# A change to a kernel

A Trainium2 kernel in Tile for eight cores. Each change is traced through the code before it is run; then its result is given, and at the end why.

## The inputs

From the reference program:

~~~python
kernel_name = 'mk_adaln_d1_jaxref_r8_e18a4b'
~~~

The reference program's inputs, by name, type and shape, before any split over the cores:

~~~text
L0_attn_x: bfloat16 [2, 1024, 256]
L0_attn_Wq: bfloat16 [256, 256]
L0_attn_Wk: bfloat16 [256, 256]
L0_attn_Wv: bfloat16 [256, 256]
L0_attn_Wg1: bfloat16 [256, 16]
L0_attn_Wg2: bfloat16 [16, 256]
L0_attn_bg2: bfloat16 [256]
L0_attn_Wgate: bfloat16 [256, 256]
L0_attn_norm_w: bfloat16 [16]
L0_attn_Wo: bfloat16 [256, 256]
L0_ffn_gate_w: bfloat16 [8, 256]
L0_ffn_expert_fc1: bfloat16 [8, 176, 256]
L0_ffn_expert_fc2: bfloat16 [8, 176, 256]
L0_ffn_expert_proj: bfloat16 [8, 256, 176]
L0_ffn_shared_fc1: bfloat16 [704, 256]
L0_ffn_shared_fc2: bfloat16 [704, 256]
L0_ffn_shared_proj: bfloat16 [256, 704]
L0_ffn_shared_gate_w: bfloat16 [1, 256]
L0_c: bfloat16 [2, 256]
L0_wmod: bfloat16 [256, 1536]
~~~

## The kernel

This version passes the check below. Parts that the changes do not touch are left out, as marked.

~~~python
import numpy as np
from concourse import bass, mybir
from concourse.kernels.custom_comms.operand import get_peer_info
from concourse.libnrt import PhysicalAddress, logical_to_physical_core_id
AF = mybir.ActivationFunctionType
ALU = mybir.AluOpType
AX = mybir.AxisListType
BF = mybir.dt.bfloat16
F32 = mybir.dt.float32
GROUPS = [list(range(8))]
EPS = 1e-5
C_ID = 0
C_U = 128
C_X0 = 256
C_X1 = 264
C_SU = 272
C_S1 = 400
C_BK = 528
C_RP = 656
C_CM = 784
C_ME = 848
C_N = 850
# ... lines 23 to 44 left out
def input_shard_spec():
    e = ("core_a", "core_b", "hbm")
    return {
        "L0_attn_x": ("core_a", ("core_b", "hbm"), None),
        "L0_c": ("core_a", None),
        "L0_ffn_expert_fc1": (e, None, None),
        "L0_ffn_expert_fc2": (e, None, None),
        "L0_ffn_expert_proj": (e, None, None),
    }
def _to_root(logical, node):
    def address(k):
        return PhysicalAddress.from_phys(logical_to_physical_core_id(k, node), node_id=node)
    return get_peer_info(address(logical), address(logical - logical % 8))
def kernel(tc, ins, outs):
# ... lines 59 to 63 left out
    V, S, T, G = nc.vector, nc.scalar, nc.tensor, nc.gpsimd
    ET = mybir.EngineType
    with tc.sbuf_pool(name="sb", bufs=1) as sb, tc.psum_pool(name="ps", bufs=6) as pp, \
            tc.psum_pool(name="pso", bufs=1) as po, tc.sbuf_pool(name="wk", bufs=4) as wk, \
            tc.tile_pool(name="dram", bufs=1, space=bass.MemoryType.DRAM) as dp, \
            tc.manual_schedule(engines={ET.PE, ET.Activation, ET.DVE, ET.Pool, ET.SP}):
        def ps(shape, name, dt=F32):
            return pp.tile(shape, dt, name=name, tag="ps")
        def sbt(shape, name, dt=BF):
            return sb.tile(shape, dt, name=name)
        mine = [sbt([128, 768], f"mine{i}") for i in range(2)]
        W = [sbt([128, 8, 768], f"W{i}") for i in range(2)]
        st = sbt([128, 66], "st", F32)
        ST = sbt([128, 8, 66], "ST", F32)
        yt = [sbt([128, 256], "y0"), sbt([128, 128], "y1a"), sbt([128, 128], "y1b")]
        YT = [sbt([128, 8, 256], f"Y{t}") for t in range(2)]
        with tc.collective(replica_groups=GROUPS, shared_outs=[W[0][:], W[1][:], ST[:], YT[0][:], YT[1][:]], sems=6) as cc:
            D = nc.sync
# ... lines 82 to 89 left out
            def wload(key, name, eng=D):
                t = sbt([128, 2, 256], name)
                eng.dma_start(out=t[:], in_=ins[key].rearrange("(k p) n -> p k n", p=128))
                return t
# ... lines 94 to 155 left out
            PD = po.tile([128, 512], F32, name="PD", tag="O0")
            def dummy(n, N=512, to=None):
                to = ps([128, 512], "PE") if to is None else to
                for _ in range(n):
                    T.matmul(to[:, 0:N], dm[:, 0:128], dm[:, 0:N], start=True, stop=True)
# ... lines 161 to 195 left out
            def modcol(b0, name):
                m = ps([128, 4], "pm")
                for j in range(4):
                    for k in range(2):
                        T.matmul(m[:, j:j + 1], wm[:, k, b0 + 128 * j:b0 + 128 * j + 128], sT[:, k:k + 1], start=(k == 0), stop=(k == 1))
                o = sbt([128, 4], name, F32)
                V.tensor_copy(out=o[:, 0:2], in_=m[:, 0:2])
                V.tensor_scalar(out=o[:, 2:4], in0=m[:, 2:4], scalar1=1.0, scalar2=None, op0=ALU.add)
                return o
# ... lines 205 to 224 left out
            xq = po.tile([128, 2, 256], BF, name="xq", tag="O1")
# ... lines 226 to 241 left out
            def ga_mm(i):
                gm = ps([128, 256], f"gm{i}")
                b0 = (512, 1280)[i]
                for k in range(2):
                    T.matmul(gm[:], sTb[:, k, :], wm[:, k, b0:b0 + 256], start=(k == 0), stop=(k == 1))
                return gm
            def ga_abs(i, gm):
                S.activation(ga_a[:, i, :], gm[:], AF.Abs, scale=2.0)
            def ga_mul(i, gm):
                V.tensor_scalar(out=ga_s[:, i, :], in0=gm[:], scalar1=0.0, scalar2=0.5, op0=ALU.is_ge, op1=ALU.subtract)
                V.scalar_tensor_tensor(out=gax[:, i, :], in0=ga_a[:, i, :], scalar=0.5, in1=ga_s[:, i, :], op0=ALU.max, op1=ALU.mult)
            kt = ps([128, 2, 256], "kt")
            for t in range(2):
                for k in range(2):
                    T.matmul(kt[:, t, :], hT[:, k, t * 128:t * 128 + 128], wk_[:, k, :], start=(k == 0), stop=(k == 1))
            vp = ps([128, 2, 256], "vp")
            for t in range(2):
                for k in range(2):
                    T.matmul(vp[:, t, :], hT[:, k, t * 128:t * 128 + 128], wv[:, k, :], start=(k == 0), stop=(k == 1))
            kT = po.tile([128, 2, 256], F32, name="kT", tag="O0")
# ... lines 262 to 264 left out
            gm0 = ga_mm(0)
            tA = ps([128, 768], "tA", BF)
            for i in range(2):
                for k in range(2):
                    T.transpose(tA[:, (2 * i + k) * 128:(2 * i + k) * 128 + 128], fA[:, i, k * 128:k * 128 + 128], idn)
            for k in range(2):
                T.transpose(tA[:, 512 + 128 * k:640 + 128 * k], pAB[:, k, 0:128], idn)
            for t in range(2):
                V.tensor_tensor(out=sp[:, t, :], in0=uu[:, t, :], in1=nz[t][:], op=ALU.max)
            S.copy(out=vt[:], in_=vp[:])
            for e in range(2):
                D.dma_start(out=Vd[64 * e:64 * e + 64], in_=vt[64 - 64 * e:128 - 64 * e])
            pid_s = nc.sync.partition_id()
            ga_abs(0, gm0)
            V.tensor_scalar(out=ga_s[:, 0, :], in0=gm0[:], scalar1=0.0, scalar2=0.5, op0=ALU.is_ge, op1=ALU.subtract)
            V.tensor_copy(out=mine[0][:], in_=tA[:])
            def v2(src, x):
                for e in range(2):
                    P = slice(64 * e, 64 * e + 64)
                    for t in range(2):
                        G.tensor_copy(out=V2[P, 2 * t + (e ^ x)].rearrange("p k (r q) -> p k r q", q=160)[:, :, :, 16 * e:16 * e + 16],
                                      in_=src[P, t].rearrange("p (k r e v) -> p k r e v", k=2, e=2, v=16)[:, :, :, e, :])
            v2(vt, 0)
            G.tensor_scalar(out=ga_a[:, 0, :], in0=ga_a[:, 0, :], scalar1=0.5, scalar2=None, op0=ALU.max)
            H = ps([128, 2, 256], "H")
            T.matmul(H[:, 0, :], ct[:, C_SU:C_SU + 128], sp[:, 0, :], start=True, stop=False)
            T.matmul(H[:, 0, :], ct[:, C_S1:C_S1 + 128], sp[:, 1, :], start=False, stop=True)
            T.matmul(H[:, 1, :], ct[:, C_SU:C_SU + 128], sp[:, 1, :], start=True, stop=True)
            gt = [ps([128, 264], f"gt{k}") for k in range(2)]
            Mp = ps([128, 68], "Mp")
            def gt_mm(k):
                for t in range(2):
                    T.matmul(gt[k][:, t * 128:t * 128 + 128], sp[:, t, k * 128:k * 128 + 128], ct[:, C_U:C_U + 128], start=True, stop=True)
                for t in range(2):
                    cx = C_X0 if t == 0 else C_X1
                    T.matmul(gt[k][:, 256:264], sp[:, t, k * 128:k * 128 + 128], ct[:, cx:cx + 8], start=(t == 0), stop=(t == 1))
            gt_mm(0)
            gt_mm(1)
            for k in range(2):
                for t in range(2):
                    T.matmul(Mp[:, 64 + k:65 + k], sp[:, t, k * 128:k * 128 + 128], ct[:, C_S1:C_S1 + 1], start=(t == 0), stop=(t == 1))
            T.matmul(Mp[:, 66:67], ct[0:16, C_RP:C_RP + 128], nw[:], start=True, stop=True)
            qT = po.tile([128, 2, 256], F32, name="qT", tag="O1")
            for m in range(2):
                for k in range(2):
                    T.matmul(qT[:, m, :], wq[:, k, m * 128:m * 128 + 128], hT[:, k, :], start=(k == 0), stop=(k == 1))
            tB = ps([128, 768], "tB", BF)
            for i in range(2):
                for k in range(2):
                    T.transpose(tB[:, (2 * i + k) * 128:(2 * i + k) * 128 + 128], fB[:, i, k * 128:k * 128 + 128], idn)
            for k in range(2):
                T.transpose(tB[:, 512 + 128 * k:640 + 128 * k], pAB[:, k, 128:256], idn)
            eH = sbt([128, 2, 256], "eH", F32)
            Ke = sbt([128, 2, 256], "Ke")
# ... lines 319 to 328 left out
            for k in range(2):
                S.activation(eN[:, k, :], gt[k][:, 0:256], AF.Exp, scale=-1.0)
            S.activation(st[:, 64:66], Mp[:, 64:66], AF.Exp)
            V.tensor_copy(out=nwf[:], in_=Mp[:, 66:67])
# ... lines 333 to 337 left out
            for k in range(2):
                S.activation(eG[:, k, :], gt[k][:], AF.Exp)
            S.copy(out=mine[1][:], in_=tB[:])
            V.tensor_tensor(out=Kh[:, 0, :], in0=kT[:, 0, :], in1=eN[:, 0, :], op=ALU.mult)
            V.tensor_tensor(out=Kh[:, 1, :], in0=kT[:, 1, :], in1=eN[:, 1, :], op=ALU.mult)
            V.tensor_tensor(out=st[:, 0:64].rearrange("p (k e v) -> p k e v", k=2, e=2), in0=Mp[:, 0:64].rearrange("p (k e v) -> p k e v", k=2, e=2),
                            in1=me[:].unsqueeze(1).unsqueeze(3).to_broadcast([128, 2, 2, 16]), op=ALU.mult)
            for e in range(2):
                V.tensor_scalar(out=Kz[:, :, :, e, :], in0=Kh[:].rearrange("p k (c l) -> p k c l", c=4), scalar1=me[:, e:e + 1], scalar2=None, op0=ALU.mult)
            fc = sbt([128, 6, 2, 2], "fc", F32)
            meb = me[:].unsqueeze(1).unsqueeze(1)
            for n0, c in ((0, 0), (3, 1), (5, 2)):
                G.tensor_tensor(out=fc[:, n0:n0 + 1], in0=eG[:, :, 256 + c:257 + c].rearrange("p k c -> p c k").unsqueeze(3).to_broadcast([128, 1, 2, 2]),
                                in1=meb.to_broadcast([128, 1, 2, 2]), op=ALU.mult)
            incS = cc.remote_dma_broadcast_einops(ST[:], st[:], remote_sem=cc.sems[1], repeat="R p f -> S p R f")
            incA = cc.remote_dma_broadcast_einops(W[0][:], mine[0][:], remote_sem=cc.sems[0], repeat="R p f -> S p R f")
            for n, p, c in ((1, 0, 1), (4, 3, 2), (2, 1, 2)):
                G.tensor_tensor(out=fc[:, n:n + 1], in0=fc[:, p:p + 1], in1=eG[:, :, 256 + c:257 + c].rearrange("p k c -> p c k").unsqueeze(3).to_broadcast([128, 1, 2, 2]), op=ALU.mult)
            v2(Vd, 1)
            kp = []
            for k in range(2):
                kp.append(ps([128, 2, 128], "kp", BF))
                for t in range(2):
                    T.transpose(kp[k][:, t, :], Kh[:, k, t * 128:t * 128 + 128], idn)
            KV1 = ps([128, 512], "KV1")
            m2p = KV1[:, 128:160]
            for j in range(4):
                for k in range(2):
                    T.matmul(m2p[:, j:j + 1], wm[:, k, 768 + 128 * j:896 + 128 * j], sT[:, k:k + 1], start=(k == 0), stop=(k == 1))
            for m in range(2):
                T.matmul(m2p[:, 4 + 9 * m:13 + 9 * m], gw[:, m * 128:m * 128 + 128], idn[0:9, 0:9], start=True, stop=True)
            gwm = sbt([128, 2, 9], "gwm", F32)
            m2 = sbt([128, 4], "m2", F32)
            V.tensor_tensor(out=Qh[:, 0, :], in0=qT[:, 0, :], in1=eG[:, 0, 0:256], op=ALU.mult)
            V.tensor_copy(out=m2[:, 0:2], in_=m2p[:, 0:2])
            V.tensor_scalar(out=m2[:, 2:4], in0=m2p[:, 2:4], scalar1=1.0, scalar2=None, op0=ALU.add)
            gwT = sbt([128, 2, 9], "gwT", F32)
            V.tensor_copy(out=gwT[:].rearrange("p k n -> p (k n)"), in_=m2p[:, 4:22])
            V.tensor_tensor(out=gwm[:], in0=gwT[:], in1=m2[:, 2:4].unsqueeze(2).to_broadcast([128, 2, 9]), op=ALU.mult)
            V.tensor_tensor(out=Qh[:, 1, :], in0=qT[:, 1, :], in1=eG[:, 1, 0:256], op=ALU.mult)
            Kt = sbt([128, 2, 256], "Kt")
            for k in range(2):
                S.copy(out=Kt[:, :, k * 128:k * 128 + 128], in_=kp[k][:])
            gp = ps([128, 2, 256], "gp")
            for m in range(2):
                for k in range(2):
                    T.matmul(gp[:, m, :], wgate[:, k, m * 128:m * 128 + 128], hT[:, k, :], start=(k == 0), stop=(k == 1))
            ge = sbt([128, 2, 256], "ge", F32)
            gb_ = sbt([128, 2, 256], "gb_")
            S.activation(ge[:], gp[:], AF.Relu, bias=c40[:])
            KV = [po.tile([128, 2, 2, 32], F32, name="KV0", tag="O0"), KV1[:, 0:128].rearrange("p (t k f) -> p t k f", t=2, k=2)]
            for cp in range(2):
                for t in range(2 - cp):
                    for k in range(2):
                        P = slice(64 * cp, 64 * cp + 64)
                        for r in range(4):
                            c0 = k * 128 + 32 * r
                            T.matmul(KV[cp][32 * r:32 * r + 32, t, k, :], Kt[P, t, c0:c0 + 32], vt[P, t, c0:c0 + 32], start=True, stop=True)
            dummy(2, N=256, to=KV1[:, 256:512])
            AT = [ps([128, 4, 2, 64], f"AT{r}") for r in range(4)]
            for k in range(2):
                for c in range(4):
                    for r in range(4):
                        T.matmul(AT[r][:, c, k, :], Kz[32 * r:32 * r + 32, k, c].rearrange("p e l -> p (e l)"),
                                 Qh[32 * r:32 * r + 32, k, 64 * c:64 * c + 64], start=True, stop=True)
            for j in (0, 2, 1):
                kv = KV[j % 2][:, j // 2].rearrange("p k (e v) -> p (k e) v", v=16)
                n0, m = (0, 3, 5)[j], 3 - j
                V.tensor_tensor(out=Sr[:, n0:n0 + m].rearrange("p c k (e v) -> p c (k e) v", v=16), in0=kv.unsqueeze(1).to_broadcast([128, m, 4, 16]),
                                in1=fc[:, n0:n0 + m].rearrange("p c k e -> p c (k e)").unsqueeze(3).to_broadcast([128, m, 4, 16]), op=ALU.mult)
            def split(dst, src):
                V.tensor_copy(out=dst[:, 0], in_=src)
                V.tensor_tensor(out=dst[:, 1], in0=src, in1=dst[:, 0], op=ALU.subtract)
            gwc = sbt([128, 2, 9], "gwc", F32)
            wgs = sbt([128, 2, 2, 9], "wgs")
            gws = sbt([128, 2, 2, 9], "gws")
            cm = ct[:, C_CM:C_CM + 64]
            Am = sbt([128, 4, 8, 64], "Am")
            Ae = sbt([128, 2, 8, 64], "Ae")
            cmb = cm.unsqueeze(1).to_broadcast([128, 8, 64])
            for r in (2, 3):
                S.copy(out=Ae[:, r - 2], in_=AT[r][:].rearrange("p c k l -> p (c k) l"))
            for r in (0, 1):
                V.tensor_tensor(out=Am[:, r], in0=AT[r][:].rearrange("p c k l -> p (c k) l"), in1=cmb, op=ALU.mult)
            for r in (2, 3):
                V.tensor_tensor(out=Am[:, r], in0=Ae[:, r - 2], in1=cmb, op=ALU.mult)
            S.activation(ge[:], ge[:], AF.Exp, scale=-1.0, bias=c40[:])
            S.activation(ge[:], ge[:], AF.Ln, bias=1.0)
            S.activation(gb_[:], ge[:], AF.Exp, scale=-1.0)
            gbr = sbt([128, 256], "gbr", F32)
            cc.wait_inc(cc.sems[1], incS, acquire=[ST[:]])
            G.tensor_copy(out=Tq[:, 1:4, :], in_=ST[:, bass.ds(gbase, 3), :])
            tq = sbt([128, 64], "tq", F32)
            for j in (2, 3):
                G.tensor_tensor(out=tq[:].rearrange("p (k f) -> p k f", k=2), in0=Tq[:, j - 1, 0:64].rearrange("p (k f) -> p k f", k=2),
                                in1=Tq[:, j, 64:66].unsqueeze(2).to_broadcast([128, 2, 32]), op=ALU.mult)
                G.tensor_tensor(out=Tq[:, j, 0:64], in0=Tq[:, j, 0:64], in1=tq[:], op=ALU.add)
            S0c = sbt([128, 4, 2, 32], "S0c")
            G.tensor_tensor(out=S0c[:], in0=Tq[:, bass.ds(gquart, 1), 0:64].rearrange("p o (k f) -> p o k f", k=2).to_broadcast([128, 4, 2, 32]),
                            in1=eG[:, :, 260:264].rearrange("p k c -> p c k").unsqueeze(3).to_broadcast([128, 4, 2, 32]), op=ALU.mult)
            wH = sbt([128, 320], "wH")
            wHr = sbt([64, 256], "wHr")
            wHp = sbt([128, 256], "wHp")
            uH = [sbt([128, 128], f"uh{t}") for t in range(2)]
            cb = [sbt([128, 128], f"cb{t}") for t in range(2)]
            G.tensor_tensor(out=gax[:, 0, :], in0=ga_a[:, 0, :], in1=ga_s[:, 0, :], op=ALU.mult)
            incB = cc.remote_dma_broadcast_einops(W[1][:], mine[1][:], remote_sem=cc.sems[2], repeat="R p f -> S p R f")
            wog = sbt([128, 2, 256], "wog")
            G.tensor_tensor(out=wog[:], in0=wo[:], in1=gax[:, 0:1, :].to_broadcast([128, 2, 256]), op=ALU.mult)
            G.memset(wH[:, 256:320], 0.0)
            for t in range(2):
                G.memset(cb[t][:], 0.0)
            G.memset(wHp[64:128], 0.0)
            for t in range(2):
                G.memset(uH[t][64:128], 0.0)
            O = [po.tile([128, 2, 128], F32, name=f"O{t}", tag=f"O{t}") for t in range(2)]
            def av(r):
                for c in range(4):
                    for k in range(2):
                        T.matmul(O[c % 2][:, k, 64 * (c // 2):64 * (c // 2) + 64], V2[:, c, k, 128 * r:128 * r + 128],
                                 Am[:, r, c * 2 + k, :], start=False, stop=False)
            def st_mm(L, c, start=False, stop=False):
                t, cp = c // 2, c % 2
                for k in range(2):
                    for r in range(4):
                        R = slice(32 * r, 32 * r + 32)
                        T.matmul(O[cp][R, k, 64 * t:64 * t + 64], L[R, k, :], Qh[R, k, 64 * c:64 * c + 64], start=(start and k == 0), stop=(stop and k == 1))
            for n, c in ((6, 0), (0, 1), (1, 2), (2, 3), (3, 2), (4, 3), (5, 3)):
                st_mm(Sr[:, n], c, start=(n in (6, 0)))
            av(0)
            gm1 = ga_mm(1)
            av(1)
            av(2)
            av(3)
            for c in range(4):
                st_mm(S0c[:, c], c, stop=(c >= 2))
            gc = KV1[:, 160:176]
            for k in range(2):
                T.matmul(gc[:, 0:9], onf[:], gwm[:, k, :], start=(k == 0), stop=(k == 1))
            gs = sbt([128, 2, 256], "gs")
            V.scalar_tensor_tensor(out=gs[:], in0=gp[:], scalar=nwf[:], in1=gb_[:], op0=ALU.mult, op1=ALU.mult)
            sq = sbt([128, 2, 2, 128], "sq")
            rr = sbt([128, 2, 2, 128], "rr", F32)
            rb = sbt([128, 2, 2, 128], "rb")
            og0 = sbt([128, 2, 2, 128], "og0")
            og = sbt([128, 2, 2, 128], "og")
            x1 = sbt([128, 2, 256], "x1", F32)
            xb = sbt([128, 2, 256], "xb")
            h2 = sbt([128, 2, 256], "h2")
            mv2 = sbt([128, 2, 2], "mv2", F32)
            rs2 = sbt([128, 2], "rs2", F32)
            krow = sbt([128, 9], "krow", F32)
            for t in range(2):
                S.activation(sq[:, t], O[t][:], AF.Square)
            def og0_mul(t):
                V.tensor_tensor(out=og0[:, t].rearrange("p k (u l) -> p k u l", u=2), in0=O[t][:].rearrange("p k (u l) -> p k u l", u=2),
                                in1=gs[:].rearrange("p k (u c l) -> p c k u l", u=2, c=2)[:, t], op=ALU.mult)
            ssl = []
            for t in range(2):
                og0_mul(t)
                ss = ps([128, 2, 128], "ss")
                ssl.append(ss)
                for k in range(2):
                    T.matmul(ss[:, k, :], ct[:, C_BK:C_BK + 128], sq[:, t, k, :], start=True, stop=True)
            for t in range(2):
                S.activation(rr[:, t], ssl[t][:], AF.Ln, bias=eps[:])
                S.activation(rb[:, t], rr[:, t], AF.Exp, scale=-0.5)
            ga_abs(1, gm1)
            S.copy(out=gbr[:], in_=gm1[:])
            G.tensor_scalar(out=ga_s[:, 1, :], in0=gbr[:], scalar1=0.0, scalar2=0.5, op0=ALU.is_ge, op1=ALU.subtract)
            G.tensor_scalar(out=ga_a[:, 1, :], in0=ga_a[:, 1, :], scalar1=0.5, scalar2=None, op0=ALU.max)
            dummy(1)
            wgT = ps([128, 2, 256], "wgT", BF)
            for k in range(2):
                for m in range(2):
                    T.transpose(wgT[:, m, k * 128:k * 128 + 128], wog[:, k, m * 128:m * 128 + 128], idn)
            wogT = sbt([128, 2, 256], "wogT")
            Atl = []
            b2 = sbt([128, 2, 6], "b2", F32)
            lgl = []
            def lg_mm(t):
                lg = KV1[:, 224 + 16 * t:240 + 16 * t]
                lgl.append(lg)
                n = 0
                for k in range(2):
                    for h in range(2):
                        T.matmul(lg[:, 0:9], og[:, t, k, :], wgs[:, h, k, :], start=(n == 0), stop=False)
                        T.matmul(lg[:, 0:9], xTr[:, k, t * 128:t * 128 + 128], gws[:, h, k, :], start=False, stop=(n == 3))
                        n += 1
            def x1_add(t):
                V.tensor_tensor(out=x1[:, t, :], in0=Atl[t][:], in1=xr[:, t, :], op=ALU.add)
            def x1_var(t):
                V.bn_aggr(out=mv2[:, t, :], in_=b2[:, t, :])
                if t == 0:
                    S.activation(rs2[:, 0:1], mv2[:, 0, 1:2], AF.Ln, bias=eps[:])
                    S.activation(rs2[:, 0:1], rs2[:, 0:1], AF.Exp, scale=-0.5)
                    S.preload_act_table_set("silu_and_others")
                else:
                    G.tensor_scalar(out=rs2[:, 1:2], in0=mv2[:, 1, 1:2], scalar1=EPS, scalar2=None, op0=ALU.add)
                    G.tensor_tensor(out=rs2[:, 1:2], in0=rs2[:, 1:2], in1=mhalf[:], op=ALU.pow)
            def post3(t):
                V.tensor_scalar(out=xb[:, t, :], in0=x1[:, t, :], scalar1=mv2[:, t, 0:1], scalar2=rs2[:, t:t + 1], op0=ALU.subtract, op1=ALU.mult)
            def post4a(t):
                hp = []
                if t == 1:
                    hp1b = po.tile([128, 2, 128], BF, name="hp1", tag="O1")
                for k in range(2):
                    hp.append(po.tile([128, 128], BF, name=f"hp{t}{k}", tag=f"O{k}") if t == 0 else hp1b[:, k, :])
                    T.transpose(hp[k] if t else hp[k][:], xb[:, t, k * 128:k * 128 + 128], idn)
                return hp
            def post4b(t, hp, ks=(0, 1)):
                for k in ks:
                    o = h2[:, k, t * 128:t * 128 + 128]
                    if t == 0:
                        V.tensor_scalar(out=o, in0=hp[k][:], scalar1=m2[:, 2 + k:3 + k], scalar2=m2[:, k:k + 1], op0=ALU.mult, op1=ALU.add)
                    else:
                        S.activation(o, hp[k], AF.Identity, scale=m2[:, 2 + k:3 + k], bias=m2[:, k:k + 1])
            def At_mm(t):
                V.tensor_tensor(out=og[:, t], in0=og0[:, t], in1=rb[:, t], op=ALU.mult)
                At = ps([128, 256], "At")
                Atl.append(At)
                for k in range(2):
                    T.matmul(At[:], og[:, t, k, :], wog[:, k, :], start=(k == 0), stop=(k == 1))
            dummy(1)
            V.tensor_tensor(out=gwc[:], in0=gwm[:], in1=gc[:, 0:9].unsqueeze(1).to_broadcast([128, 2, 9]), op=ALU.subtract)
            At_mm(0)
            V.tensor_copy(out=wogT[:], in_=wgT[:])
            V.tensor_copy(out=gws[:, 0], in_=gwc[:])
            x1_add(0)
            kr = KV1[:, 176:192]
            for k in range(2):
                T.matmul(kr[:, 0:9], m2[:, k:k + 1].to_broadcast([128, 128]), gwT[:, k, :], start=(k == 0), stop=(k == 1))
            dummy(1)
            At_mm(1)
            V.bn_stats(out=b2[:, 0, :], in_=x1[:, 0, :])
            V.tensor_tensor(out=gws[:, 1], in0=gwc[:], in1=gws[:, 0], op=ALU.subtract)
            x1_var(0)
            WG = KV1[:, 192:224].rearrange("p (m n) -> p m n", m=2)
            for m in range(2):
                n = 0
                for k in range(2):
                    for h in range(2):
                        T.matmul(WG[:, m, 0:9], wogT[:, k, m * 128:m * 128 + 128], gws[:, h, k, :], start=(n == 0), stop=(n == 3))
                        n += 1
            x1_add(1)
            V.tensor_copy(out=wgs[:, 0], in_=WG[:, :, 0:9])
            V.tensor_tensor(out=wgs[:, 1], in0=WG[:, :, 0:9], in1=wgs[:, 0], op=ALU.subtract)
            tHH = ps([128, 2, 256], "tHH", BF)
            tH = tHH[:, 0, :].rearrange("p (a f) -> p a f", f=64)
            for i in range(2):
                for k in range(2):
                    T.transpose(tH[:, 2 * i + k, :], fH[:, i, k * 128:k * 128 + 128], idn[0:64, 0:64])
            for k in range(2):
                T.transpose(tHH[0:64, 1, 128 * k:128 * k + 128], pH[:, k, :], idn)
            dummy(1)
            post3(0)
            hp0 = post4a(0)
            dummy(1)
            lg_mm(0)
            lg_mm(1)
            V.bn_stats(out=b2[:, 1, :], in_=x1[:, 1, :])
            post4b(0, hp0, (0,))
            x1_var(1)
            post4b(0, hp0, (1,))
            V.tensor_copy(out=krow[:], in_=kr[:, 0:9])
            G.tensor_tensor(out=gax[:, 1, :], in0=ga_a[:, 1, :], in1=ga_s[:, 1, :], op=ALU.mult)
            S.copy(out=wH[:, 0:256], in_=tHH[:, 0, :])
            S.copy(out=wHr[:], in_=tHH[0:64, 1, :])
            cc.wait_inc(cc.sems[0], incA, acquire=[W[0][:]])
            for r0 in (0, 4):
                G.tensor_tensor(out=W[0][:, r0:r0 + 4, 512:768], in0=W[0][:, r0:r0 + 4, 512:768],
                                in1=gax[:, 1:2, :].to_broadcast([128, 4, 256]), op=ALU.mult)
            cc.wait_inc(cc.sems[2], incB, acquire=[W[1][:]])
            for r0 in (0, 4):
                G.tensor_tensor(out=W[1][:, r0:r0 + 4, 512:768], in0=W[1][:, r0:r0 + 4, 512:768],
                                in1=gax[:, 1:2, :].to_broadcast([128, 4, 256]), op=ALU.mult)
            G.tensor_tensor(out=wHp[0:64], in0=wHr[:], in1=gax[0:64, 1, :], op=ALU.mult)
            combT = [sbt([16, 128], f"combT{t}") for t in range(2)]
            def w2(n, name, dt=F32):
                return [sbt([128, n], f"{name}{t}", dt) for t in range(2)]
            l9, m8, dd, th, den, ex, sm, mk = (w2(n, nm) for n, nm in ((9, "l9"), (8, "m8"), (8, "dd"), (9, "th"), (8, "den"), (8, "ex"), (1, "sm"), (8, "mk")))
            def rt_logits(t):
                V.scalar_tensor_tensor(out=l9[t][:], in0=lgl[t][:, 0:9], scalar=rs2[:, t:t + 1], in1=krow[:], op0=ALU.mult, op1=ALU.add)
                V.max(out=m8[t][:], in_=l9[t][:, 0:8])
            def rt_tanh(t):
                S.activation(th[t][:, 8:9], l9[t][:, 8:9], AF.Tanh, scale=0.5)
                V.tensor_tensor(out=dd[t][:], in0=l9[t][:, 0:8], in1=m8[t][:, 0:1].to_broadcast([128, 8]), op=ALU.subtract)
                S.activation(th[t][:, 0:8], dd[t][:], AF.Tanh, scale=0.5)
            def rt_mask(t):
                V.tensor_tensor(out=mk[t][:], in0=l9[t][:, 0:8], in1=m8[t][:, 1:2].to_broadcast([128, 8]), op=ALU.is_ge)
            def rt_den(t):
                V.tensor_scalar(out=den[t][:], in0=th[t][:, 0:8], scalar1=-1.0, scalar2=1.0, op0=ALU.mult, op1=ALU.add)
                V.tensor_scalar(out=cb[t][:, 8:16], in0=th[t][:, 8:9].to_broadcast([128, 8]), scalar1=0.5, scalar2=0.5, op0=ALU.mult, op1=ALU.add)
                V.reciprocal(out=den[t][:], in_=den[t][:])
            def rt_exp(t):
                V.scalar_tensor_tensor(out=ex[t][:], in0=th[t][:, 0:8], scalar=1.0, in1=den[t][:], op0=ALU.add, op1=ALU.mult)
            def rt_sum(t):
                V.tensor_reduce(out=sm[t][:], in_=ex[t][:], op=ALU.add, axis=AX.X)
                V.tensor_tensor(out=mk[t][:], in0=mk[t][:], in1=ex[t][:], op=ALU.mult)
                V.reciprocal(out=sm[t][:], in_=sm[t][:])
            def rt_comb(t):
                V.tensor_scalar(out=cb[t][:, 0:8], in0=mk[t][:], scalar1=sm[t][:], scalar2=None, op0=ALU.mult)
            def rt_out(t):
                ctp = po.tile([128, 128], BF, name="ctp", tag="O0")
                T.transpose(ctp[:], cb[t][:], idn)
                S.copy(out=combT[t][:], in_=ctp[0:16])
                D.dma_start(out=cbd[t], in_=combT[t][:])
            cbd = dp.tile([2, 16, 128], BF, name="cbd")
            MO = {}
            GR = [(0, 0), (0, 4), (1, 0), (1, 4)]
            def up(t, g, us):
                w, r0 = GR[g]
                hh = [ps([128, 4, 128], f"h{i}") for i in range(2)]
                def mm(i, j, k, start, stop):
                    T.matmul(hh[i][:, j, :], W[w][:, r0 + j, (2 * i + k) * 128:(2 * i + k) * 128 + 128], h2[:, k, t * 128:t * 128 + 128], start=start, stop=stop)
                if t == 0 and g == 0:
                    for k in range(2):
                        for i in range(2):
                            for j in range(4):
                                mm(i, j, k, k == 0 and j == 0, k == 1 and j == 3)
                else:
                    for i in range(2):
                        for j in range(4):
                            for k in range(2):
                                mm(i, j, k, k == 0, k == 1)
                s = wk.tile([128, 4, 128], BF, name="s", tag="s")
                S.activation(s[:], hh[0][:], AF.Silu)
                h = hh[1]
                if t == 1 and g >= 2:
                    h = wk.tile([128, 4, 128], BF, name="hs", tag="hs")
                us.append((s, h))
                return hh[1], h
            def u_mul(t, g, us):
                s, h = us[g]
                u = sbt([128, 4, 128], f"u{t}{g}")
                V.tensor_tensor(out=u[:], in0=s[:], in1=h[:], op=ALU.mult)
                us[g] = u
            def uph(t, us):
                h1 = ps([128, 2, 128], "h1h")
                for i in range(2):
                    for k in range(2):
                        T.matmul(h1[:, i, :], wH[:, (2 * i + k) * 64:(2 * i + k) * 64 + 128], h2[:, k, t * 128:t * 128 + 128], start=(k == 0), stop=(k == 1))
                s = wk.tile([64, 128], BF, name="sh", tag="sh")
                S.activation(s[:], h1[0:64, 0, :], AF.Silu)
                us.append((s, h1))
            def uh_mul(t, us):
                s, h1 = us[4]
                V.tensor_tensor(out=uH[t][0:64], in0=s[:], in1=h1[0:64, 1, :], op=ALU.mult)
                us[4] = uH[t]
            CB = [[sbt([128, 8, 128], f"CB{t}{w}") for w in range(2)] for t in range(2)]
            CBH = sbt([64, 2, 128], "CBH")
            def comb_load():
                for t in range(2):
                    D.dma_start(out=CB[t][0][:], in_=cbd[t, 0:8, :].unsqueeze(0).to_broadcast([128, 8, 128]))
                    D.dma_start(out=CB[t][1][0:48], in_=cbd[t, 0:8, :].unsqueeze(0).to_broadcast([48, 8, 128]))
                    D.dma_start(out=CB[t][1][48:128], in_=cbd[t, 8:16, :].unsqueeze(0).to_broadcast([80, 8, 128]))
                    D.dma_start(out=CBH[:, t, :], in_=cbd[t, 8:9, :].to_broadcast([64, 128]))
            def comb(t, g, us, E=V):
                w, r0 = GR[g]
                E.tensor_tensor(out=us[g][:], in0=us[g][:], in1=CB[t][w][:, r0:r0 + 4, :], op=ALU.mult)
            def combh(t, us):
                V.tensor_tensor(out=us[4][0:64], in0=us[4][0:64], in1=CBH[:, t, :], op=ALU.mult)
            PARTS = ((0, slice(0, 256)), (1, slice(0, 128)), (1, slice(128, 256)))
            def down(m, g, us, first=False, last=False):
                c = PARTS[m][1]
                if first:
                    MO[m] = po.tile([128, c.stop - c.start], F32, name=f"MO{m}", tag=f"O{(0, 1, 0)[m]}")
                if g == 4:
                    T.matmul(MO[m][:], us[4][:], wHp[:, c], start=first, stop=last)
                    return
                w, r0 = GR[g]
                for j in range(4):
                    T.matmul(MO[m][:], us[g][:, j, :], W[w][:, r0 + j, 512 + c.start:512 + c.stop], start=(first and j == 0), stop=(last and j == 3))
            od = out.rearrange("b t c -> (b t) c").rearrange("(r t u l) c -> t u l r c", t=2, u=2, l=64)
            def store(u, t):
                nc.sync.dma_start(out=od[t, u], in_=YT[u][64 * t:64 * t + 64])
            def fin(i):
                t, c = PARTS[i]
                V.tensor_tensor(out=yt[i][:], in0=MO[i][:], in1=x1[:, t, c], op=ALU.add)
            u0, u1 = [], []
            rt_logits(0)
            rt_tanh(0)
            rt_mask(0)
            up(0, 0, u0)
            rt_logits(1)
            rt_den(0)
            rt_tanh(1)
            rt_exp(0)
            rt_mask(1)
            rt_sum(0)
            rt_den(1)
            rt_comb(0)
            up(0, 1, u0)
            post3(1)
            up(0, 2, u0)
            rt_out(0)
            hp1 = post4a(1)
            post4b(1, hp1)
            u_mul(0, 0, u0)
            rt_exp(1)
            rt_sum(1)
            rt_comb(1)
            up(0, 3, u0)
            uph(0, u0)
            rt_out(1)
            comb_load()
            u_mul(0, 1, u0)
            u_mul(0, 2, u0)
            u_mul(0, 3, u0)
            uh_mul(0, u0)
            up(1, 0, u1)
            u_mul(1, 0, u1)
            up(1, 1, u1)
            u_mul(1, 1, u1)
            hc = up(1, 2, u1)
            S.copy(out=hc[1][:], in_=hc[0][:])
            comb(0, 0, u0)
            comb(0, 1, u0)
            u_mul(1, 2, u1)
            hc = up(1, 3, u1)
            S.copy(out=hc[1][:], in_=hc[0][:])
            uph(1, u1)
            comb(0, 2, u0)
# ... lines 761 to 791 left out
~~~

## The check

Each version is built for the chip and then run in the instruction-level simulator with its race detector on. The run must end, and the outputs must be finite and agree with the reference within bounds. A version can fail by a data race, a semaphore race, a deadlock, NaN or inf, wrong values, a read of memory that it has not written, or a refusal by the build. The simulator fills memory that was never written with NaN and refuses most reads of bytes that still belong to an earlier tile. Tile gives a tile its slot at its first write; tiles of one tag take their slots in the order in which the code first writes them, while other ready work may be reordered; a deadlock over slots is found when the kernel is built.

## Change 1, to the kernel above

~~~diff
--- before.py
+++ after.py
@@ -476,6 +476,7 @@
                 T.matmul(gc[:, 0:9], onf[:], gwm[:, k, :], start=(k == 0), stop=(k == 1))
             gs = sbt([128, 2, 256], "gs")
             V.scalar_tensor_tensor(out=gs[:], in0=gp[:], scalar=nwf[:], in1=gb_[:], op0=ALU.mult, op1=ALU.mult)
+            V.tensor_tensor(out=gwc[:], in0=gwm[:], in1=gc[:, 0:9].unsqueeze(1).to_broadcast([128, 2, 9]), op=ALU.subtract)
             sq = sbt([128, 2, 2, 128], "sq")
             rr = sbt([128, 2, 2, 128], "rr", F32)
             rb = sbt([128, 2, 2, 128], "rb")
@@ -483,7 +484,7 @@
             og = sbt([128, 2, 2, 128], "og")
             x1 = sbt([128, 2, 256], "x1", F32)
             xb = sbt([128, 2, 256], "xb")
-            h2 = sbt([128, 2, 256], "h2")
+            h2 = [sbt([128, 2, 128], f"h2{t}") for t in range(2)]
             mv2 = sbt([128, 2, 2], "mv2", F32)
             rs2 = sbt([128, 2], "rs2", F32)
             krow = sbt([128, 9], "krow", F32)
@@ -499,20 +500,22 @@
                 ssl.append(ss)
                 for k in range(2):
                     T.matmul(ss[:, k, :], ct[:, C_BK:C_BK + 128], sq[:, t, k, :], start=True, stop=True)
+            Atl = [ps([128, 256], "At")]
+            T.matmul(Atl[0][:], idn, xr[:, 0, :], start=True, stop=False)
+            kr = KV1[:, 176:192]
+            for k in range(2):
+                T.matmul(kr[:, 0:9], m2[:, k:k + 1].to_broadcast([128, 128]), gwT[:, k, :], start=(k == 0), stop=(k == 1))
             for t in range(2):
                 S.activation(rr[:, t], ssl[t][:], AF.Ln, bias=eps[:])
                 S.activation(rb[:, t], rr[:, t], AF.Exp, scale=-0.5)
             ga_abs(1, gm1)
-            S.copy(out=gbr[:], in_=gm1[:])
-            G.tensor_scalar(out=ga_s[:, 1, :], in0=gbr[:], scalar1=0.0, scalar2=0.5, op0=ALU.is_ge, op1=ALU.subtract)
-            G.tensor_scalar(out=ga_a[:, 1, :], in0=ga_a[:, 1, :], scalar1=0.5, scalar2=None, op0=ALU.max)
-            dummy(1)
             wgT = ps([128, 2, 256], "wgT", BF)
             for k in range(2):
                 for m in range(2):
                     T.transpose(wgT[:, m, k * 128:k * 128 + 128], wog[:, k, m * 128:m * 128 + 128], idn)
             wogT = sbt([128, 2, 256], "wogT")
-            Atl = []
+            Atl.append(ps([128, 256], "At"))
+            T.matmul(Atl[1][:], idn, xr[:, 1, :], start=True, stop=False)
             b2 = sbt([128, 2, 6], "b2", F32)
             lgl = []
             def lg_mm(t):
@@ -524,19 +527,20 @@
                         T.matmul(lg[:, 0:9], og[:, t, k, :], wgs[:, h, k, :], start=(n == 0), stop=False)
                         T.matmul(lg[:, 0:9], xTr[:, k, t * 128:t * 128 + 128], gws[:, h, k, :], start=False, stop=(n == 3))
                         n += 1
-            def x1_add(t):
-                V.tensor_tensor(out=x1[:, t, :], in0=Atl[t][:], in1=xr[:, t, :], op=ALU.add)
-            def x1_var(t):
+            def x1_stats(t):
+                V.bn_stats(out=b2[:, t, :], in_=Atl[t][:])
+            def x1_aggr(t):
                 V.bn_aggr(out=mv2[:, t, :], in_=b2[:, t, :])
+            def x1_rs(t):
                 if t == 0:
-                    S.activation(rs2[:, 0:1], mv2[:, 0, 1:2], AF.Ln, bias=eps[:])
+                    S.activation(rs2[:, 0:1], mv2[:, 0, 1:2], AF.Ln, bias=EPS)
                     S.activation(rs2[:, 0:1], rs2[:, 0:1], AF.Exp, scale=-0.5)
                     S.preload_act_table_set("silu_and_others")
                 else:
                     G.tensor_scalar(out=rs2[:, 1:2], in0=mv2[:, 1, 1:2], scalar1=EPS, scalar2=None, op0=ALU.add)
                     G.tensor_tensor(out=rs2[:, 1:2], in0=rs2[:, 1:2], in1=mhalf[:], op=ALU.pow)
             def post3(t):
-                V.tensor_scalar(out=xb[:, t, :], in0=x1[:, t, :], scalar1=mv2[:, t, 0:1], scalar2=rs2[:, t:t + 1], op0=ALU.subtract, op1=ALU.mult)
+                V.tensor_scalar(out=xb[:, t, :], in0=(x1[:, 1, :] if t else Atl[0][:]), scalar1=mv2[:, t, 0:1], scalar2=rs2[:, t:t + 1], op0=ALU.subtract, op1=ALU.mult)
             def post4a(t):
                 hp = []
                 if t == 1:
@@ -547,31 +551,26 @@
                 return hp
             def post4b(t, hp, ks=(0, 1)):
                 for k in ks:
-                    o = h2[:, k, t * 128:t * 128 + 128]
+                    o = h2[t][:, k, :]
                     if t == 0:
                         V.tensor_scalar(out=o, in0=hp[k][:], scalar1=m2[:, 2 + k:3 + k], scalar2=m2[:, k:k + 1], op0=ALU.mult, op1=ALU.add)
                     else:
                         S.activation(o, hp[k], AF.Identity, scale=m2[:, 2 + k:3 + k], bias=m2[:, k:k + 1])
             def At_mm(t):
                 V.tensor_tensor(out=og[:, t], in0=og0[:, t], in1=rb[:, t], op=ALU.mult)
-                At = ps([128, 256], "At")
-                Atl.append(At)
-                for k in range(2):
-                    T.matmul(At[:], og[:, t, k, :], wog[:, k, :], start=(k == 0), stop=(k == 1))
+                for k in range(2):
+                    T.matmul(Atl[t][:], og[:, t, k, :], wog[:, k, :], start=False, stop=(k == 1))
             dummy(1)
-            V.tensor_tensor(out=gwc[:], in0=gwm[:], in1=gc[:, 0:9].unsqueeze(1).to_broadcast([128, 2, 9]), op=ALU.subtract)
             At_mm(0)
             V.tensor_copy(out=wogT[:], in_=wgT[:])
             V.tensor_copy(out=gws[:, 0], in_=gwc[:])
-            x1_add(0)
-            kr = KV1[:, 176:192]
-            for k in range(2):
-                T.matmul(kr[:, 0:9], m2[:, k:k + 1].to_broadcast([128, 128]), gwT[:, k, :], start=(k == 0), stop=(k == 1))
-            dummy(1)
-            At_mm(1)
-            V.bn_stats(out=b2[:, 0, :], in_=x1[:, 0, :])
+            V.tensor_copy(out=krow[:], in_=kr[:, 0:9])
             V.tensor_tensor(out=gws[:, 1], in0=gwc[:], in1=gws[:, 0], op=ALU.subtract)
-            x1_var(0)
+            x1_stats(0)
+            S.copy(out=x1[:, 0, :], in_=Atl[0][:])
+            S.copy(out=gbr[:], in_=gm1[:])
+            G.tensor_scalar(out=ga_s[:, 1, :], in0=gbr[:], scalar1=0.0, scalar2=0.5, op0=ALU.is_ge, op1=ALU.subtract)
+            G.tensor_scalar(out=ga_a[:, 1, :], in0=ga_a[:, 1, :], scalar1=0.5, scalar2=None, op0=ALU.max)
             WG = KV1[:, 192:224].rearrange("p (m n) -> p m n", m=2)
             for m in range(2):
                 n = 0
@@ -579,9 +578,12 @@
                     for h in range(2):
                         T.matmul(WG[:, m, 0:9], wogT[:, k, m * 128:m * 128 + 128], gws[:, h, k, :], start=(n == 0), stop=(n == 3))
                         n += 1
-            x1_add(1)
+            At_mm(1)
+            x1_aggr(0)
             V.tensor_copy(out=wgs[:, 0], in_=WG[:, :, 0:9])
+            x1_rs(0)
             V.tensor_tensor(out=wgs[:, 1], in0=WG[:, :, 0:9], in1=wgs[:, 0], op=ALU.subtract)
+            post3(0)
             tHH = ps([128, 2, 256], "tHH", BF)
             tH = tHH[:, 0, :].rearrange("p (a f) -> p a f", f=64)
             for i in range(2):
@@ -589,20 +591,16 @@
                     T.transpose(tH[:, 2 * i + k, :], fH[:, i, k * 128:k * 128 + 128], idn[0:64, 0:64])
             for k in range(2):
                 T.transpose(tHH[0:64, 1, 128 * k:128 * k + 128], pH[:, k, :], idn)
-            dummy(1)
-            post3(0)
-            hp0 = post4a(0)
-            dummy(1)
             lg_mm(0)
             lg_mm(1)
-            V.bn_stats(out=b2[:, 1, :], in_=x1[:, 1, :])
+            hp0 = post4a(0)
+            dummy(2)
+            x1_stats(1)
+            x1_aggr(1)
             post4b(0, hp0, (0,))
-            x1_var(1)
+            x1_rs(1)
             post4b(0, hp0, (1,))
-            V.tensor_copy(out=krow[:], in_=kr[:, 0:9])
             G.tensor_tensor(out=gax[:, 1, :], in0=ga_a[:, 1, :], in1=ga_s[:, 1, :], op=ALU.mult)
-            S.copy(out=wH[:, 0:256], in_=tHH[:, 0, :])
-            S.copy(out=wHr[:], in_=tHH[0:64, 1, :])
             cc.wait_inc(cc.sems[0], incA, acquire=[W[0][:]])
             for r0 in (0, 4):
                 G.tensor_tensor(out=W[0][:, r0:r0 + 4, 512:768], in0=W[0][:, r0:r0 + 4, 512:768],
@@ -620,7 +618,8 @@
                 V.scalar_tensor_tensor(out=l9[t][:], in0=lgl[t][:, 0:9], scalar=rs2[:, t:t + 1], in1=krow[:], op0=ALU.mult, op1=ALU.add)
                 V.max(out=m8[t][:], in_=l9[t][:, 0:8])
             def rt_tanh(t):
-                S.activation(th[t][:, 8:9], l9[t][:, 8:9], AF.Tanh, scale=0.5)
+                if t:
+                    S.activation(th[t][:, 8:9], l9[t][:, 8:9], AF.Tanh, scale=0.5)
                 V.tensor_tensor(out=dd[t][:], in0=l9[t][:, 0:8], in1=m8[t][:, 0:1].to_broadcast([128, 8]), op=ALU.subtract)
                 S.activation(th[t][:, 0:8], dd[t][:], AF.Tanh, scale=0.5)
             def rt_mask(t):
@@ -649,7 +648,7 @@
                 w, r0 = GR[g]
                 hh = [ps([128, 4, 128], f"h{i}") for i in range(2)]
                 def mm(i, j, k, start, stop):
-                    T.matmul(hh[i][:, j, :], W[w][:, r0 + j, (2 * i + k) * 128:(2 * i + k) * 128 + 128], h2[:, k, t * 128:t * 128 + 128], start=start, stop=stop)
+                    T.matmul(hh[i][:, j, :], W[w][:, r0 + j, (2 * i + k) * 128:(2 * i + k) * 128 + 128], h2[t][:, k, :], start=start, stop=stop)
                 if t == 0 and g == 0:
                     for k in range(2):
                         for i in range(2):
@@ -676,7 +675,7 @@
                 h1 = ps([128, 2, 128], "h1h")
                 for i in range(2):
                     for k in range(2):
-                        T.matmul(h1[:, i, :], wH[:, (2 * i + k) * 64:(2 * i + k) * 64 + 128], h2[:, k, t * 128:t * 128 + 128], start=(k == 0), stop=(k == 1))
+                        T.matmul(h1[:, i, :], wH[:, (2 * i + k) * 64:(2 * i + k) * 64 + 128], h2[t][:, k, :], start=(k == 0), stop=(k == 1))
                 s = wk.tile([64, 128], BF, name="sh", tag="sh")
                 S.activation(s[:], h1[0:64, 0, :], AF.Silu)
                 us.append((s, h1))
@@ -716,30 +715,34 @@
                 V.tensor_tensor(out=yt[i][:], in0=MO[i][:], in1=x1[:, t, c], op=ALU.add)
             u0, u1 = [], []
             rt_logits(0)
+            S.activation(th[0][:, 8:9], l9[0][:, 8:9], AF.Tanh, scale=0.5)
+            S.copy(out=x1[:, 1, :], in_=Atl[1][:])
             rt_tanh(0)
+            S.copy(out=wH[:, 0:256], in_=tHH[:, 0, :])
             rt_mask(0)
             up(0, 0, u0)
             rt_logits(1)
             rt_den(0)
             rt_tanh(1)
+            S.copy(out=wHr[:], in_=tHH[0:64, 1, :])
             rt_exp(0)
             rt_mask(1)
             rt_sum(0)
             rt_den(1)
             rt_comb(0)
             up(0, 1, u0)
+            rt_out(0)
+            rt_exp(1)
             post3(1)
+            rt_sum(1)
+            rt_comb(1)
             up(0, 2, u0)
-            rt_out(0)
+            rt_out(1)
             hp1 = post4a(1)
             post4b(1, hp1)
             u_mul(0, 0, u0)
-            rt_exp(1)
-            rt_sum(1)
-            rt_comb(1)
             up(0, 3, u0)
             uph(0, u0)
-            rt_out(1)
             comb_load()
             u_mul(0, 1, u0)
             u_mul(0, 2, u0)
~~~

### Trace

1. The diff, hunk by hunk.
   - `gwc` subtract moves up, behind `gs` (DVE, reads `gc` in KV1).
   - `h2` becomes two tiles `h20`, `h21` of [128, 2, 128].
   - `Atl[0]`, `Atl[1]` (tag `ps`) are opened early with `T.matmul(Atl[t][:], idn, xr[:, t, :], start=True, stop=False)`. The `kr` matmuls move up. `gbr`, `ga_s`, `ga_a` move down and one `dummy(1)` goes.
   - `x1_add` and `x1_var` become `x1_stats`, `x1_aggr`, `x1_rs`. The first Ln takes `bias=EPS`. `post3(0)` reads PSUM.
   - `post4b` indexes `h2[t]`, and `At_mm` accumulates with `start=False`.
   - `krow`, `x1[:, 0]`, `At_mm(1)`, `lg_mm`, `post4a(0)` are reordered, and the two ACT copies into `wH` and `wHr` leave this place.
   - `rt_tanh` issues the column-8 Tanh only for t=1.
   - `up` and `uph` read `h2[t]`.
   - The tail gains the t=0 Tanh, the copy to `x1[:, 1]`, and the copies to `wH` and `wHr`; `rt_out(1)`, `rt_exp(1)`, `rt_sum(1)`, `rt_comb(1)`, `post3(1)` are reordered.

2. `gwc`: are its inputs ready? `gc[:, 0:9]` is written by the two `onf`/`gwm` matmuls just above, `gwm` by DVE earlier, and `gwc` is already created. DVE reads one PSUM input, `gc`. Its later readers, `gws[:, 0]` and `gws[:, 1]`, still follow.

3. `h2`: t=0 writes `h2[0][:, k, :]` and t=1 writes `h2[1][:, k, :]`, each 128 columns. `up` and `uph` read the same t and k. All printed uses are renamed, and the total size is unchanged.

4. At accumulation: can another `start=True` erase the residual between the identity matmul and `At_mm`? The Trainium skill's PSUM page says the first matmul clears bits over its whole 2 KiB bank on the quadrants written. `Atl[t]` is a `ps` tile in its own bank. The intervening `kr`, `wgT`, dummy and `WG` writes go to other tiles. The bits stay set, so k=0 and k=1 with `start=False` add to `xr`. The allocation line of `xr` is left out, so its dtype cannot be checked here.

5. KV1 columns: `gc` 160:176, `kr` 176:192, `WG` 192:224, `lg` 224:256. `kr` starts after `gc` has stopped, so no open group loses bits. `lg_mm(0)` closes before `lg_mm(1)` opens. `krow` is copied after `kr` and before `rt_logits`.

6. `ps` slots, six of them: does early opening of the At tiles lock the pool? After `gp` and AT0 to AT3 drain, the live set is KV1, gm1, ss0, ss1, At0, wgT: six. `Atl[1]` needs one freed. The Ln on `ssl[0]` is its last reader; on ACT it waits only for the `ss` matmul, already issued on PE. At1 takes that slot and the dummy takes ss1's. gm1 now stays until the moved `gbr` copy, which waits for `At_mm(0)`; that allocates nothing. wgT is freed by `wogT`. At `tHH` the live set is KV1, At0, At1, perhaps gm1 and wgT, plus the finished dummy: room exists. At `up(0, 0)` KV1, tHH and possibly At1 are held, leaving three for h0 and h1. `up(0, 3)` needs at most three held h1 tiles plus two. No cycle appears here.

7. Tags O0 and O1: `hp00`/`hp01` are released by `post4b(0)`. The two `ctp` tiles on O0 are separated by the `combT[0]` copy; `hp1` follows on O1. These orders are consistent on PE and ACT.

8. Tanh: `rt_den(0)` reads `th[0][:, 8:9]`, now written by the added line after `rt_logits(0)`. `rt_den(1)` reads the column that `rt_tanh(1)` writes. Both are covered.

9. `x1`: `S.copy(out=x1[:, 0, :], in_=Atl[0][:])` comes after `At_mm(0)`. `x1[:, 1]` is copied before `post3(1)` reads it. `post3(0)` reads `Atl[0]` with SBUF scalars, one PSUM tensor. `bias=EPS` is a float; the Trainium skill's ScalarE page allows an immediate bias, and the kernel uses `bias=1.0`. How the builder materialises 1e-5 is not shown, so a small risk remains.

10. The moved copies out of `tHH`: does each still precede its reader in the code?
   - `wH[:, 0:256]` is written by `S.copy(out=wH[:, 0:256], in_=tHH[:, 0, :])` after `rt_tanh(0)`. Its reader is `uph(0, u0)`, later. Columns 256:320 come from the memset. Covered.
   - `wHr` is created by `wHr = sbt([64, 256], "wHr")`. Its one printed reader is `G.tensor_tensor(out=wHp[0:64], in0=wHr[:], in1=gax[0:64, 1, :], op=ALU.mult)`. That line stands behind the W[1] loop and before `combT`. No hunk contains it: the hunk holding the removed copies ends inside the W[0] loop, and the next begins inside `rt_logits`. So it did not move.
   - The new write, `S.copy(out=wHr[:], in_=tHH[0:64, 1, :])`, comes after `rt_tanh(1)`, past `up(0, 0, u0)`.

11. Could anything else fill `wHr` before that read? It is created after the incS wait. Every line from there to the Pool multiply is printed, and none writes it. The left-out tail runs after line 760, later still. So in traced order the Pool multiply reads a tile with no earlier write. Tile derives dependencies from access history: the read has no producer, and the later ACT copy can only become a write-after-read. Waiting does not repair this, since no edge makes Pool wait for ACT. All 64×256 elements are affected on every schedule.

12. Consequence: `wHp[0:64]` would carry never-written values into `down(m, 4, ...)`. Because a slot is given at first write, the read may meet a tile without a slot. Either way the first thing met is the read of unwritten memory, ahead of NaN in an output.

13. Weighing: slots, banks, accumulation and the tail order close. The float bias is a possible build matter, and `xr`'s dtype is unseen. The `wHr` read before its write is certain from printed lines. The forecast is a failure by reading memory that was never written, at the `wHp[0:64]` multiply.

Verdict before the run: it reads memory that it has not written, or goes out of bounds (chance of passing: 3 in 100).

### Result

The version read memory that it had not written, or went out of bounds.

~~~text
concourse.bass_interp.WorkerFailure: Worker process crashed during simulation: 3 (exit code 1), 4 (exit code 1), 5 (exit code 1), 6 (exit code 1), 7 (exit code 1)
Worker 3 raised RuntimeError: Attempt to read data for sbuf tensor wHr_541 (id: 91) accessed memory that's uninitialized
(The other workers' errors are in this exception's `raised`, and on stderr.)
~~~

## Trying a fix

Steps 10 and 11 found this fault: worker 3's `wHr_541` (id 91) is the [64, 256] tile read by the `wHp[0:64]` Pool multiply ahead of the moved `S.copy`. The read must follow that copy; moving the multiply keeps the deferred ACT copy.

~~~diff
--- before.py
+++ after.py
@@ -610,5 +610,4 @@
                 G.tensor_tensor(out=W[1][:, r0:r0 + 4, 512:768], in0=W[1][:, r0:r0 + 4, 512:768],
                                 in1=gax[:, 1:2, :].to_broadcast([128, 4, 256]), op=ALU.mult)
-            G.tensor_tensor(out=wHp[0:64], in0=wHr[:], in1=gax[0:64, 1, :], op=ALU.mult)
             combT = [sbt([16, 128], f"combT{t}") for t in range(2)]
             def w2(n, name, dt=F32):
@@ -726,4 +725,5 @@
             rt_tanh(1)
             S.copy(out=wHr[:], in_=tHH[0:64, 1, :])
+            G.tensor_tensor(out=wHp[0:64], in0=wHr[:], in1=gax[0:64, 1, :], op=ALU.mult)
             rt_exp(0)
             rt_mask(1)
~~~

The multiply now has the ACT copy as its producer, and `gax[:, 1, :]` and the `wHp[64:128]` memset still come earlier. Its printed reader is `down` with `g == 4`, likely called only in the left-out tail. No tile or PSUM slot is added, and the failing version had already been built. What remains is a second fault hidden by the first, such as a wrong value from the early opened `Atl` groups. Chance of passing: 88 in 100.

The patched version passed the check.

The pass confirms that the `wHp[0:64]` multiply needed the copy into `wHr` before it, and that no second fault hid behind the first in the simulator; the patched version was not run on a chip. The patch cures the fault and keeps the deferred copy. The multiply on Pool now waits for that copy. Restoring the copy ahead of the multiply would be another place to mend.

## Why change 1 failed

The rule comes from the check, and the message confirms it: memory must be written before it is read. Tile takes its dependencies from the accesses in code order, so a write placed after a read can only be ordered behind it.

By the code a chip would be harmed too: rows 0 to 63 of `wHp` would be built from whatever those SBUF bytes held. Not run on a chip. In the passing kernel the copy stood before the multiply and protected it.

The trace in hindsight. The forecast was right, by the right cause. Steps 10 and 11 decided it, and both hold.

Step 4 could not check the dtype of `xr`, and step 9 left open how `bias=EPS` is built. The failing version reached simulation and the patched version, which keeps both, passed the check, so both are settled as far as build and simulator go. The same pass shows that the slots and tags of steps 6 and 7 do not deadlock in the build. The second consequence in step 12, a tile without a slot, was not what the message reports.

To carry over. When a change moves the instruction that fills a tile further down the code, look up every reader that needs what it writes, including readers in lines no hunk shows, and check that each still comes after the moved write.
